# DLRM tower: bilinear field interactions followed by a three-layer MLP

A Trainium2 kernel in raw Bass, and a series of changes to it. Each change is traced through the code, then its result is given.

The batch is processed in blocks of 512 rows; GpSimd gathers embedding rows, Tensor transposes them by pairs of fields (duos), and Scalar, Vector and GpSimd split them into high and low halves in `x_stack`. During the first block the pair weights are split likewise, chunk by chunk, in the five slots of `w_ring` and stored to `w_split`; later blocks reload them from there. For each of 400 tiles Tensor multiplies weights and stacked halves into `u_ps`, Vector multiplies by `x_exact` into `prod`, and Tensor sums over the embedding dimension into `z_ps`. Scalar moves the sums to `z_sb`, and the MLP runs on them during the next block. Every engine runs its own program, and semaphores alone order the engines and DMAs.

## The inputs

The reference program's inputs, by name, type and shape:

~~~text
dense_ctx: float32 [2048, 16]
ids: int32 [2048, 40]
tbl_0: float32 [1000, 64]
tbl_1: float32 [1250, 64]
tbl_2: float32 [1000, 64]
tbl_3: float32 [12500, 64]
tbl_4: float32 [12500, 64]
tbl_5: float32 [1000, 64]
tbl_6: float32 [1000, 64]
tbl_7: float32 [1000, 64]
tbl_8: float32 [12500, 64]
tbl_9: float32 [12500, 64]
tbl_10: float32 [1000, 64]
tbl_11: float32 [125000, 64]
tbl_12: float32 [1250, 64]
tbl_13: float32 [125000, 64]
tbl_14: float32 [1000, 64]
tbl_15: float32 [1250, 64]
tbl_16: float32 [1250, 64]
tbl_17: float32 [1250, 64]
tbl_18: float32 [125000, 64]
tbl_19: float32 [12500, 64]
tbl_20: float32 [1000, 64]
tbl_21: float32 [12500, 64]
tbl_22: float32 [1250, 64]
tbl_23: float32 [1000, 64]
tbl_24: float32 [1000, 64]
tbl_25: float32 [12500, 64]
tbl_26: float32 [1000, 64]
tbl_27: float32 [1000, 64]
tbl_28: float32 [1000, 64]
tbl_29: float32 [12500, 64]
tbl_30: float32 [1000, 64]
tbl_31: float32 [1000, 64]
tbl_32: float32 [1000, 64]
tbl_33: float32 [1000, 64]
tbl_34: float32 [1000, 64]
tbl_35: float32 [1000, 64]
tbl_36: float32 [1000, 64]
tbl_37: float32 [1250, 64]
tbl_38: float32 [1250, 64]
tbl_39: float32 [1000, 64]
W_top1: float32 [796, 512]
b_top1: float32 [512]
W_top2: float32 [512, 256]
b_top2: float32 [256]
W_top3: float32 [256, 1]
L0_rec_W: float32 [780, 64, 64]
~~~

## The kernel

This version passes the check below.

~~~python
from contextlib import ExitStack
import concourse.bass as bass
import numpy as np
from concourse import mybir
ALU = mybir.AluOpType
ACT = mybir.ActivationFunctionType
F32 = mybir.dt.float32
F32R = mybir.dt.float32r
I32 = mybir.dt.int32
P = 128
FIELDS, DIM = 40, 64
DUOS = FIELDS // 2
BLOCK = 512
SUB = BLOCK // P
CHUNK = 8
W_SLOTS = 5
W_AHEAD = TAIL = 2
STACK_DUOS = 4
ROW_SLOTS = 10
U_SLOTS = 3
PROD_SLOTS = 8
LOOK = 3
LOOK_FIRST = [1] * 8 + [2] * 12
LOW_LAG = 1
VECTOR_LOWS = 12
EARLY = 3
TILES = [(i, m) for i in range(FIELDS - 2, -1, -1) for m in range(DUOS - 1, (i + 1) // 2 - 1, -1)]
NT = len(TILES)
GROUP = 8
GROUPS = NT // GROUP
PAIRS2 = NT // 2
CHUNKS = NT // CHUNK
K_GROUPS = 64 // GROUP
ZK = -(-NT // 64)
Z_LAST = NT - 64 * (ZK - 1)
DENSE_ROW = 96
FIRST_TILE = {i: min(t for t, (f, _) in enumerate(TILES) if f == i) for i in range(FIELDS - 1)}
LAST_TILE = {i: max(t for t, (f, _) in enumerate(TILES) if f == i) for i in range(FIELDS - 1)}
def pair_index(i, j):
    return i * (2 * FIELDS - i - 1) // 2 + j - i - 1
def z_place(t):
    k, r = divmod(t, 64)
    strips = 4 if k < ZK - 1 else 3
    return k, r % strips, 2 * (r // strips)
def duo_tiles_before(n):
    return n * n
def w1_rows(n_dense):
    rows = np.zeros((P, ZK), np.int32)
    for t, (i, m) in enumerate(TILES):
        k, strip, r = z_place(t)
        for par in range(2):
            j = 2 * m + par
            if j > i:
                rows[32 * strip + r + par, k] = pair_index(i, j)
    n_pairs = FIELDS * (FIELDS - 1) // 2
    rows[DENSE_ROW:DENSE_ROW + n_dense, ZK - 1] = n_pairs + np.arange(n_dense)
    return rows
def chunk_segments(c):
    out, t = [], CHUNK * c
    while t < CHUNK * (c + 1):
        i = TILES[t][0]
        n = min(LAST_TILE[i] + 1, CHUNK * (c + 1)) - t
        m_low = TILES[t + n - 1][1]
        out.append((t - CHUNK * c, i, m_low, n))
        t += n
    return out
def weight_place(t):
    c = t // CHUNK
    for pos, i, m_low, n in chunk_segments(c):
        if TILES[t][0] == i:
            return c % W_SLOTS, pos + TILES[t][1] - m_low
    raise AssertionError
WEIGHTS_AT = {}
for _c in range(CHUNKS):
    WEIGHTS_AT.setdefault(max(0, _c - W_SLOTS + 1), []).append(_c)
_dmas = [len(chunk_segments(c)) for c in range(CHUNKS)]
for _c in range(CHUNKS):
    for _pos, _i, _m, _n in chunk_segments(_c):
        if _i == 0 and _m == 0:
            _dmas[_c] += 1
RAW_DMAS = [sum(_dmas[c % 2:c + 1:2]) for c in range(CHUNKS)]
def duos_at(first):
    at = {}
    for n in range(EARLY, DUOS):
        look = LOOK if not first else LOOK_FIRST[n]
        g = max(0, duo_tiles_before(n) // GROUP - look)
        if n >= STACK_DUOS:
            g = max(g, (duo_tiles_before(n - STACK_DUOS + 1) - 1) // GROUP + 1)
        assert g <= duo_tiles_before(n) // GROUP
        at.setdefault(g, []).append(n)
    return at
LOW_AT = {}
for _n in range(VECTOR_LOWS, DUOS):
    _k = min(max(_n + 1, 4 + duo_tiles_before(_n) // 12), _n + ROW_SLOTS - 1)
    LOW_AT.setdefault(_k, []).append(_n)
GATHERS_AT = {6: [10], 7: [11], 8: [12], 9: [13], 10: [14], 11: [15], 12: [16, 17], 13: [18, 19],
              14: [0, 1], 15: [2, 3], 16: [4, 5], 17: [6], 18: [7], 19: [8, 9]}
def order_of_period(first=False, last=False):
    mlp_at = {0: ("l1", 0, -1), 2: ("l1", 1, -1), 3: ("l1", 2, -1), 4: ("l1", 3, -1),
              5: ("l2", 0, -1), 6: ("l2", 1, -1), 8: ("l3", 0, -1)}
    g1, g2 = GROUPS - 2, GROUPS - 1
    if first:
        out = [("duo", 0, 0), ("duo", 1, 0), ("duo", 2, 0)]
    else:
        out = [("duo", 0, 0), ("main", g1, -1), ("duo", 1, 0), ("sum", g1 - 1, -1), ("duo", 2, 0),
               ("main", g2, -1), ("sum", g1, -1), ("sum", g2, -1)]
    if last:
        return [ev for ev in out if ev[0] != "duo"] + [mlp_at[k] for k in sorted(mlp_at)]
    for g in range(GROUPS - TAIL):
        duos = [("duo", n, 0) for n in duos_at(first).get(g, [])]
        out += duos[:1] + [("main", g, 0)] + duos[1:]
        if not first and g in mlp_at:
            out.append(mlp_at[g])
        if g:
            out.append(("sum", g - 1, 0))
        if g == GROUPS - 10:
            out.append(("dense", 0, 0))
    return out
def is_first(b):
    return isinstance(b, int) and b == 0
def fields_of(n):
    m = DUOS - 1 - n
    return [f for f in (2 * m + 1, 2 * m) if f < FIELDS - 1]
def lows_at(order):
    at = {}
    for k, (what, n, _) in enumerate(order):
        if what == "duo":
            _, g, before = next(ev for ev in order[k:] if ev[0] == "main")
            pair = LOW_LAG
            if not before:
                pair = max(0, min(pair, (duo_tiles_before(n) - GROUP * g) // 2 - 1))
            at.setdefault((g, before, pair), []).append(n)
    return at
def turn_uses(order):
    events = [ev for ev in order if ev[0] in ("duo", "l1", "l2", "l3", "dense")]
    return {ev: u for u, ev in enumerate(events)}
def dlrm_tower(nc, dense_ctx, ids, tables, W_top1, b_top1, W_top2, b_top2, W_top3, W_pair,
               w1_row_ids, out):
    BATCH, N_DENSE = dense_ctx.shape
    H1, H2 = W_top2.shape
    M1, M2 = H1 // P, H2 // P
    NB = BATCH // BLOCK
    NS = BATCH // P
    assert M1 == 4 and M2 == 2 and GROUPS * GROUP == NT and CHUNKS * CHUNK == NT
    order_first, order_later, order_last = (order_of_period(first=True), order_of_period(),
                                            order_of_period(last=True))
    uses_first, uses_later, uses_last = map(turn_uses, (order_first, order_later, order_last))
    n_first, n_later = len(uses_first), len(uses_later)
    def moves(b, n):
        of_slot = [len(fields_of(k)) for k in range(n % STACK_DUOS, DUOS, STACK_DUOS)]
        return 2 * 16 * (sum(of_slot) * b + sum(of_slot[:n // STACK_DUOS + 1]))
    def mlp_bank(use):
        return u_ps[:, use, :] if use < 2 * U_SLOTS else turn_ps
    def turns_before(b):
        return 0 if is_first(b) else b * n_later + (n_first - n_later)
    with ExitStack() as ctx:
        def sb(name, shape, dt=F32):
            return ctx.enter_context(nc.sbuf_tensor(name, shape, dt))
        def psum(name, shape):
            return ctx.enter_context(nc.psum_tensor(name, shape, F32))
        def sem(name):
            return ctx.enter_context(nc.semaphore(name))
        u_ps = psum("u_ps", [P, 2 * U_SLOTS, BLOCK])
        z_ps = psum("z_ps", [P, BLOCK])
        turn_ps = psum("turn_ps", [P, BLOCK])
        rows = sb("rows", [P, ROW_SLOTS, SUB, P])
        x_exact = sb("x_exact", [P, DUOS, BLOCK])
        x_stack = sb("x_stack", [P, 2 * STACK_DUOS, 2, BLOCK], F32R)
        w_ring = sb("w_ring", [P, W_SLOTS, CHUNK * P], F32R)
        raw_or_h1 = sb("raw_or_h1", [P, 4, BLOCK])
        prod = sb("prod", [P, PROD_SLOTS, 2, BLOCK])
        z_sb = sb("z_sb", [P, ZK, BLOCK])
        h2_sb = sb("h2_sb", [P, M2, BLOCK])
        y_row = sb("y_row", [P, BLOCK])
        w1_sb = sb("w1_sb", [P, ZK, H1])
        w2_sb = sb("w2_sb", [P, M1, H2])
        w3_sb = sb("w3_sb", [P, M2])
        b1_sb = sb("b1_sb", [P, M1])
        b2_sb = sb("b2_sb", [P, M2])
        ident = sb("ident", [P, P])
        ones_both = sb("ones_both", [P, 62])
        ones_odd = sb("ones_odd", [P, 62])
        dense_all = sb("dense_all", [P, NS, N_DENSE])
        dense_blk = sb("dense_blk", [P, SUB, N_DENSE])
        ids_all = sb("ids_all", [P, NS, FIELDS], I32)
        ids_blk = [sb(f"ids_blk{h}", [P, SUB, FIELDS // 2], I32) for h in range(2)]
        w1_ids = sb("w1_ids", [P, ZK], I32)
        raw = raw_or_h1[0:DIM].rearrange("p a b -> p (a b)").rearrange("p (s c) -> p s c", s=2)
        h1_sb = raw_or_h1
        w_split = nc.dram_tensor("w_split", (CHUNKS, P, CHUNK * P), F32, kind="Internal").ap()
        ids_in = sem("ids_in")
        w1_ids_in = sem("w1_ids_in")
        dense_in = sem("dense_in")
        mlp_in = sem("mlp_in")
        w1_in = sem("w1_in")
        rows_in = [sem(f"rows_in{s}") for s in range(ROW_SLOTS)]
        raw_in = [sem(f"raw_in{s}") for s in range(2)]
        w_in = [sem(f"w_in{s}") for s in range(W_SLOTS)]
        w_out = [sem(f"w_out{s}") for s in range(W_SLOTS)]
        ids_copied = sem("ids_copied")
        rows_free = sem("rows_free")
        ident_zero = sem("ident_zero")
        ident_done = sem("ident_done")
        ones_zero = sem("ones_zero")
        ones_done = sem("ones_done")
        whi_done = sem("whi_done")
        wlo_done = sem("wlo_done")
        hi_done = sem("hi_done")
        lo_done = sem("lo_done")
        lo_odd_done = sem("lo_odd_done")
        dense_copied = sem("dense_copied")
        stacked = [sem(f"stacked{s}") for s in range(STACK_DUOS)]
        turned = sem("turned")
        turn_read = sem("turn_read")
        mains_done = sem("mains_done")
        prods_done = sem("prods_done")
        sums_done = sem("sums_done")
        z_read = sem("z_read")
        y_done = sem("y_done")
        y_out = sem("y_out")
        block = ctx.enter_context(nc.Block())
        @block.sync
        def _(sp):
            sp.dma_start(ids_all[:], ids.rearrange("(s p) f -> p s f", p=P)).then_inc(ids_in, 16)
            def load_raw(c):
                for pos, i, m_low, n in chunk_segments(c):
                    dst = raw[:, c % 2, pos * P:(pos + n) * P].rearrange("d (q e) -> d q e", e=DIM)
                    first, skip = 2 * m_low, 0
                    if first == i == 0:
                        sp.dma_start(dst[:, 0], W_pair[0]).then_inc(raw_in[c % 2], 16)
                        first, skip = 1, 1
                    lo = pair_index(i, first)
                    sp.dma_start(dst[:, skip:], W_pair[lo:lo + 2 * n - skip].rearrange(
                        "q d e -> d q e")).then_inc(raw_in[c % 2], 16)
            def load_small():
                sp.dma_start(w2_sb[:], W_top2.rearrange("(k p) n -> p k n", p=P)).then_inc(mlp_in, 16)
                sp.dma_start(w3_sb[:], W_top3.rearrange("(k p) o -> p (k o)", p=P),
                             allow_slow_non_contiguous=True).then_inc(mlp_in, 16)
                sp.dma_start(b1_sb[:], b_top1.rearrange("(m p) -> p m", p=P),
                             allow_slow_non_contiguous=True).then_inc(mlp_in, 16)
                sp.dma_start(b2_sb[:], b_top2.rearrange("(m p) -> p m", p=P),
                             allow_slow_non_contiguous=True).then_inc(mlp_in, 16)
                sp.dma_start(w1_ids[:], w1_row_ids).then_inc(w1_ids_in, 16)
                sp.dma_start(dense_all[:], dense_ctx.rearrange("(s p) f -> p s f", p=P)).then_inc(dense_in, 16)
            def pass_chunk(c):
                sp.wait_ge(wlo_done, c + 1)
                sp.sem_inc(w_in[c % W_SLOTS], 16)
                sp.dma_start(w_split[c], w_ring[:, c % W_SLOTS, :].bitcast(F32)).then_inc(w_out[c % W_SLOTS], 16)
                if c + 2 < CHUNKS:
                    load_raw(c + 2)
            def load_chunk(b, c):
                sp.wait_ge(mains_done, NT * b + CHUNK * (c + 1 - W_SLOTS))
                sp.dma_start(w_ring[:, c % W_SLOTS, :].bitcast(F32), w_split[c]).then_inc(w_in[c % W_SLOTS], 16)
            def move_across(b, n):
                def move(f, to_stack, from_stack):
                    own, other = (slice(0, DIM), slice(DIM, P)) if f % 2 == 0 else (slice(DIM, P), slice(0, DIM))
                    x = x_stack[:, 2 * (n % STACK_DUOS) + f % 2]
                    sp.dma_start(x[other, to_stack, :].bitcast(F32), x[own, from_stack, :].bitcast(F32)).then_inc(
                        stacked[n % STACK_DUOS], 16)
                sp.wait_ge(hi_done, DUOS * b + n + 1)
                for f in fields_of(n):
                    move(f, 1 - f % 2, f % 2)
                sp.wait_ge(lo_done, DUOS * b + n + 1)
                move(fields_of(n)[-1], 0, 1)
                if n >= 1:
                    sp.wait_ge(lo_odd_done, (DUOS - 1) * b + n)
                    move(fields_of(n)[0], 1, 0)
            def run_period(b, order):
                for what, n, before in order:
                    c = n + W_AHEAD
                    if what == "duo":
                        move_across(b, n)
                    elif what == "main" and is_first(b):
                        for split in WEIGHTS_AT.get(n + 1, []):
                            pass_chunk(split)
                    elif what == "main" and c < CHUNKS:
                        load_chunk(b + before, c)
                    elif what == "main" and order is not order_last:
                        load_chunk(b, c - CHUNKS)
            load_raw(0)
            load_raw(1)
            load_small()
            for c in WEIGHTS_AT[0]:
                pass_chunk(c)
            run_period(0, order_first)
            for s in range(W_SLOTS):
                sp.wait_ge(w_out[s], 16 * (CHUNKS // W_SLOTS))
            with sp.Fori(1, NB) as b:
                run_period(b, order_later)
        @block.gpsimd
        def _(pool):
            nc.gpsimd.memset(ident[:], 0.0).then_inc(ident_zero, 1)
            pool.wait_ge(ident_zero, 1)
            nc.gpsimd.affine_select(out=ident[:], in_=ident[:], compare_op=ALU.not_equal, fill=1.0,
                                    base=0, pattern=[[-1, P]], channel_multiplier=1).then_inc(ident_done, 1)
            def copy_ids(b, half):
                nc.gpsimd.tensor_copy(
                    ids_blk[half][:],
                    ids_all[:, bass.ds(b * SUB, SUB), (1 - half) * FIELDS // 2:(2 - half) * FIELDS // 2],
                ).then_inc(ids_copied, 1)
                pool.wait_ge(ids_copied, 2 * b + half + 1)
            def gather(n, par):
                half = n // ROW_SLOTS
                f = 2 * (DUOS - 1 - n) + par
                at = f - (1 - half) * FIELDS // 2
                for s in range(SUB):
                    nc.gpsimd.indirect_dma_start(
                        rows[:, n % ROW_SLOTS, s, par * DIM:(par + 1) * DIM], None, tables[f],
                        bass.IndirectOffsetOnAxis(ap=ids_blk[half][:, s, at:at + 1], axis=0),
                    ).then_inc(rows_in[n % ROW_SLOTS], 16)
            def low_half(b, n):
                pool.wait_ge(hi_done, DUOS * b + n + 1)
                x = x_stack[0:DIM, 2 * (n % STACK_DUOS)]
                nc.gpsimd.tensor_tensor(x[:, 1, :], x_exact[0:DIM, n, :], x[:, 0, :].bitcast(F32),
                                        ALU.subtract).then_inc(lo_done, 1)
            def gather_duo(b, n, uses_before, uses, between=()):
                half = n // ROW_SLOTS
                if n % ROW_SLOTS == 0:
                    if not is_first(b):
                        for s in range(ROW_SLOTS):
                            pool.wait_ge(rows_in[s], 2 * SUB * 16 * (2 * b + half - 1))
                    copy_ids(b, half)
                if half == 1:
                    pool.wait_ge(turned, turns_before(b) + uses["duo", n - ROW_SLOTS, 0] + 1)
                elif not is_first(b):
                    pool.wait_ge(turned, turns_before(b - 1) + uses_before["duo", n + ROW_SLOTS, 0] + 1)
                pool.sem_inc(rows_free, 1)
                gather(n, 1)
                for low in between:
                    if low == VECTOR_LOWS:
                        pool.wait_ge(lo_done, VECTOR_LOWS)
                    low_half(0, low)
                gather(n, 0)
            pool.wait_ge(ids_in, 16)
            for k in range(DUOS + ROW_SLOTS):
                if k < DUOS:
                    gather_duo(0, k, None, uses_first, LOW_AT.get(k, []))
                else:
                    gather_duo(1, k - DUOS, uses_first, None, LOW_AT.get(k, []))
                if k == DUOS + 1:
                    pool.wait_ge(w1_ids_in, 16)
                    for t in range(ZK):
                        nc.gpsimd.indirect_dma_start(
                            w1_sb[:, t, :], None, W_top1,
                            bass.IndirectOffsetOnAxis(ap=w1_ids[:, t:t + 1], axis=0)).then_inc(w1_in, 16)
            with pool.Fori(1, NB - 1) as b:
                for n in range(DUOS):
                    low_half(b, n)
                    for k in GATHERS_AT.get(n, []):
                        if k >= ROW_SLOTS:
                            gather_duo(b, k, uses_later, uses_later)
                        else:
                            gather_duo(b + 1, k, uses_later, uses_later)
            for n in range(DUOS):
                low_half(NB - 1, n)
                for k in GATHERS_AT.get(n, []):
                    if k >= ROW_SLOTS:
                        gather_duo(NB - 1, k, uses_later, uses_later)
        @block.tensor
        def _(pe):
            def turn_bank(b, use):
                if not (is_first(b) and use == 0):
                    pe.wait_ge(turn_read, turns_before(b) + use)
                return turn_ps
            def duo(b, n, use):
                bank = turn_bank(b, use)
                pe.wait_ge(rows_in[n % ROW_SLOTS], 2 * SUB * 16 * (2 * b + n // ROW_SLOTS + 1))
                for s in range(SUB):
                    op = pe.transpose(bank[:, s * P:(s + 1) * P], rows[:, n % ROW_SLOTS, s, :], ident[:])
                op.then_inc(turned, 1)
            def main(b, g):
                for t in range(GROUP * g, GROUP * g + GROUP):
                    i, m = TILES[t]
                    c = t // CHUNK
                    q = t // 2
                    if t % CHUNK == 0:
                        pe.wait_ge(w_in[c % W_SLOTS], b * (16 * CHUNKS // W_SLOTS) + 16 * (c // W_SLOTS + 1))
                    n = DUOS - 1 - i // 2
                    if t == duo_tiles_before(n):
                        pe.wait_ge(hi_done, DUOS * b + n + 1)
                        pe.wait_ge(lo_done, DUOS * b + n + 1)
                        if n >= 1:
                            pe.wait_ge(lo_odd_done, (DUOS - 1) * b + n)
                        pe.wait_ge(stacked[n % STACK_DUOS], moves(b, n))
                    if t % 2 == 0 and q >= U_SLOTS:
                        pe.wait_ge(prods_done, PAIRS2 * b + q - U_SLOTS + 1)
                    elif t % 2 == 0 and not is_first(b):
                        held = max(h for h in range(PAIRS2) if h % U_SLOTS == q)
                        pe.wait_ge(prods_done, PAIRS2 * b + held - PAIRS2 + 1)
                    slot, pos = weight_place(t)
                    w = w_ring[:, slot, pos * P:(pos + 1) * P]
                    x = x_stack[:, 2 * (n % STACK_DUOS) + i % 2]
                    u = u_ps[:, 2 * (q % U_SLOTS) + t % 2, :]
                    pe.matmul(u, w, x[:, 0, :], start=True, stop=False)
                    pe.matmul(u, w, x[:, 1, :], start=False, stop=True).then_inc(mains_done, 1)
            def sums(b, g):
                for t in range(GROUP * g, GROUP * g + GROUP):
                    i, m = TILES[t]
                    k, strip, row = z_place(t)
                    if t % 2 == 0:
                        pe.wait_ge(prods_done, PAIRS2 * b + t // 2 + 1)
                    if t == 64 * k and not (is_first(b) and k == 0):
                        pe.wait_ge(z_read, ZK * b + k)
                    ones = ones_odd if i == 2 * m else ones_both
                    strips = 4 if k < ZK - 1 else 3
                    r = t - 64 * k
                    tiles = 64 if k < ZK - 1 else Z_LAST
                    op = pe.matmul(z_ps[32 * strip:32 * strip + 32, :], ones[:, 30 - row:62 - row],
                                   prod[:, t // 2 % PROD_SLOTS, t % 2, :],
                                   start=(r < strips), stop=(r >= tiles - strips))
                op.then_inc(sums_done, 1)
            def mlp(b, ev, use):
                if b is not NB:
                    bank = turn_bank(b, use)
                else:
                    bank = mlp_bank(use)
                    if ev in (("l2", 0, -1), ("l3", 0, -1)):
                        pe.wait_ge(turn_read, turns_before(b) + use)
                if ev[0] == "l1":
                    if ev[1] == 0:
                        pe.wait_ge(w1_in, 16 * ZK)
                        pe.wait_ge(mlp_in, 64)
                    cols = slice(ev[1] * P, (ev[1] + 1) * P)
                    for k in range(ZK):
                        if ev[1] == 0 and k in (0, ZK - 1):
                            pe.wait_ge(z_read, ZK * (b - 1) + (ZK - 1 if k == 0 else ZK))
                        op = pe.matmul(bank[:], w1_sb[:, k, cols], z_sb[:, k, :], start=(k == 0), stop=(k == ZK - 1))
                elif ev[0] == "l2":
                    cols = slice(ev[1] * P, (ev[1] + 1) * P)
                    for k in range(M1):
                        op = pe.matmul(bank[:], w2_sb[:, k, cols], h1_sb[:, k, :], start=(k == 0), stop=(k == M1 - 1))
                else:
                    for k in range(M2):
                        op = pe.matmul(bank[0:1, :], w3_sb[:, k:k + 1], h2_sb[:, k, :],
                                       start=(k == 0), stop=(k == M2 - 1))
                op.then_inc(turned, 1)
            def dense(b, use):
                bank = turn_bank(b, use)
                pe.wait_ge(dense_copied, b + 1)
                for s in range(SUB):
                    op = pe.transpose(bank[0:N_DENSE, s * P:(s + 1) * P], dense_blk[:, s, :], ident[:])
                op.then_inc(turned, 1)
            def run_period(b, order, uses):
                for ev in order:
                    what, n, before = ev
                    if what == "duo":
                        duo(b, n, uses[ev])
                    elif what == "main":
                        main(b + before, n)
                    elif what == "sum":
                        sums(b + before, n)
                    elif what == "dense":
                        dense(b, uses[ev])
                    elif what in ("l1", "l2", "l3"):
                        mlp(b, ev, uses[ev])
            pe.wait_ge(ident_done, 1)
            pe.wait_ge(ones_done, 1)
            run_period(0, order_first, uses_first)
            with pe.Fori(1, NB) as b:
                run_period(b, order_later, uses_later)
            run_period(NB, order_last, uses_last)
        @block.vector
        def _(dve):
            nc.vector.memset(ones_both[:], 0.0)
            nc.vector.memset(z_sb[DENSE_ROW:P, ZK - 1, :], 0.0).then_inc(ones_zero, 1)
            nc.vector.memset(ones_odd[:], 0.0).then_inc(ones_zero, 1)
            dve.wait_ge(ones_zero, 2)
            nc.vector.memset(ones_both[0:DIM, 30:31], 1.0)
            nc.vector.memset(ones_both[DIM:P, 31:32], 1.0)
            nc.vector.memset(ones_odd[DIM:P, 31:32], 1.0).then_inc(ones_done, 1)
            def weight_low(c):
                dve.wait_ge(whi_done, c + 1)
                slot = w_ring[:, c % W_SLOTS, :]
                nc.vector.tensor_tensor(slot[DIM:P], raw[:, c % 2, :], slot[0:DIM].bitcast(F32),
                                        ALU.subtract).then_inc(wlo_done, 1)
            def low_half_even(n):
                dve.wait_ge(hi_done, n + 1)
                x = x_stack[0:DIM, 2 * (n % STACK_DUOS)]
                nc.vector.tensor_tensor(x[:, 1, :], x_exact[0:DIM, n, :], x[:, 0, :].bitcast(F32),
                                        ALU.subtract).then_inc(lo_done, 1)
            def low_half_odd(b, n):
                dve.wait_ge(hi_done, DUOS * b + n + 1)
                x = x_stack[DIM:P, 2 * (n % STACK_DUOS) + 1]
                nc.vector.tensor_tensor(x[:, 0, :], x_exact[DIM:P, n, :], x[:, 1, :].bitcast(F32),
                                        ALU.subtract).then_inc(lo_odd_done, 1)
            def products(b, q, x_ready):
                t = 2 * q
                for tt in (t, t + 1):
                    n = DUOS - 1 - TILES[tt][1]
                    if TILES[tt][0] == 2 * TILES[tt][1]:
                        dve.wait_ge(turn_read, x_ready(n))
                dve.wait_ge(mains_done, NT * b + t + 2)
                if not (is_first(b) and q < PROD_SLOTS):
                    dve.wait_ge(sums_done, GROUPS * b + (t - 2 * PROD_SLOTS) // GROUP + 1)
                n0, n1 = (DUOS - 1 - TILES[tt][1] for tt in (t, t + 1))
                bank = 2 * (q % U_SLOTS)
                if n1 == n0 + 1:
                    op = nc.vector.tensor_tensor(prod[:, q % PROD_SLOTS], u_ps[:, bank:bank + 2, :],
                                                 x_exact[:, n0:n0 + 2, :], ALU.mult)
                else:
                    nc.vector.tensor_tensor(prod[:, q % PROD_SLOTS, 0], u_ps[:, bank, :], x_exact[:, n0, :], ALU.mult)
                    op = nc.vector.tensor_tensor(prod[:, q % PROD_SLOTS, 1], u_ps[:, bank + 1, :],
                                                 x_exact[:, n1, :], ALU.mult)
                op.then_inc(prods_done, 1)
            def run_period(b, order, uses):
                lows = lows_at(order)
                for what, n, before in order:
                    def x_ready(duo):
                        return turns_before(b) + (uses["duo", duo, 0] + 1 if not before else 0)
                    if what == "main":
                        for pair in range(GROUP // 2):
                            for duo in lows.get((n, before, pair), []):
                                if is_first(b) and duo < VECTOR_LOWS:
                                    low_half_even(duo)
                                if duo >= 1:
                                    low_half_odd(b, duo)
                            products(b + before, GROUP // 2 * n + pair, x_ready)
                        if is_first(b):
                            for c in WEIGHTS_AT.get(n + 1, []):
                                weight_low(c)
            for c in WEIGHTS_AT[0]:
                weight_low(c)
            run_period(0, order_first, uses_first)
            with dve.Fori(1, NB) as b:
                run_period(b, order_later, uses_later)
            run_period(NB, order_last, uses_last)
        @block.scalar
        def _(act):
            def weight_high(c):
                act.wait_ge(raw_in[c % 2], 16 * RAW_DMAS[c])
                if c >= W_SLOTS:
                    act.wait_ge(mains_done, CHUNK * (c - W_SLOTS + 1))
                    act.wait_ge(w_out[c % W_SLOTS], 16 * (c // W_SLOTS))
                nc.scalar.copy(w_ring[0:DIM, c % W_SLOTS, :], raw[:, c % 2, :]).then_inc(whi_done, 1)
            def turn_bank(b, use):
                act.wait_ge(turned, turns_before(b) + use + 1)
                return turn_ps
            def duo(b, n, use):
                first = is_first(b)
                bank = turn_bank(b, use)
                if not first:
                    t = FIRST_TILE[0] + n
                    act.wait_ge(prods_done, PAIRS2 * (b - 1) + t // 2 + 1)
                nc.scalar.copy(x_exact[:, n, :], bank[:]).then_inc(turn_read, 1)
                if n >= STACK_DUOS:
                    act.wait_ge(mains_done, NT * b + duo_tiles_before(n - STACK_DUOS + 1))
                elif not first:
                    held = max(h for h in range(DUOS) if h % STACK_DUOS == n)
                    act.wait_ge(mains_done, NT * (b - 1) + duo_tiles_before(held + 1))
                act.wait_ge(turn_read, turns_before(b) + use + 1)
                for f in fields_of(n):
                    at, hi = (slice(0, DIM), 0) if f % 2 == 0 else (slice(DIM, P), 1)
                    x = x_stack[:, 2 * (n % STACK_DUOS) + f % 2]
                    op = nc.scalar.copy(x[at, hi, :], x_exact[at, n, :])
                op.then_inc(hi_done, 1)
            def move_z(b, k):
                act.wait_ge(sums_done, GROUPS * b + min(K_GROUPS * (k + 1), GROUPS))
                rows_used = P if k < ZK - 1 else DENSE_ROW
                nc.scalar.copy(z_sb[0:rows_used, k, :], z_ps[0:rows_used, :]).then_inc(z_read, 1)
            def mlp(b, ev, use):
                bank = turn_bank(b, use) if b is not NB else mlp_bank(use)
                if b is NB:
                    act.wait_ge(turned, turns_before(b) + use + 1)
                if ev[0] == "l1":
                    if ev[1] == 0:
                        act.wait_ge(wlo_done, CHUNKS)
                    nc.scalar.activation(h1_sb[:, ev[1], :], bank[:], ACT.Relu,
                                         bias=b1_sb[:, ev[1]:ev[1] + 1]).then_inc(turn_read, 1)
                elif ev[0] == "l2":
                    nc.scalar.activation(h2_sb[:, ev[1], :], bank[:], ACT.Relu,
                                         bias=b2_sb[:, ev[1]:ev[1] + 1]).then_inc(turn_read, 1)
                else:
                    nc.scalar.copy(y_row[0:1, :], bank[0:1, :]).then_inc(turn_read, 1)
                    act.wait_ge(turn_read, turns_before(b) + use + 1)
                    act.dma_start(out.rearrange("n o -> o n")[:, bass.ds((b - 1) * BLOCK, BLOCK)],
                                  y_row[0:1, :]).then_inc(y_out, 16)
            def dense(b, use):
                bank = turn_bank(b, use)
                if not is_first(b):
                    act.wait_ge(y_out, 16 * b)
                nc.scalar.copy(z_sb[DENSE_ROW:DENSE_ROW + N_DENSE, ZK - 1, :], bank[0:N_DENSE]).then_inc(turn_read, 1)
            def copy_dense(b):
                if not is_first(b):
                    act.wait_ge(turned, turns_before(b))
                nc.scalar.copy(dense_blk[:], dense_all[:, bass.ds(b * SUB, SUB), :]).then_inc(dense_copied, 1)
            def run_period(b, order, uses):
                for ev in order:
                    what, n, before = ev
                    if what == "duo":
                        duo(b, n, uses[ev])
                    elif what == "main":
                        if is_first(b):
                            for c in WEIGHTS_AT.get(n + 1, []):
                                weight_high(c)
                        if n == 6:
                            copy_dense(b)
                    elif what == "sum":
                        if n % K_GROUPS == K_GROUPS - 1 or n == GROUPS - 1:
                            move_z(b + before, n // K_GROUPS)
                    elif what == "dense":
                        dense(b, uses[ev])
                    else:
                        mlp(b, ev, uses[ev])
            for c in WEIGHTS_AT[0]:
                weight_high(c)
            act.wait_ge(dense_in, 16)
            act.wait_ge(mlp_in, 64)
            act.wait_ge(ones_zero, 2)
            run_period(0, order_first, uses_first)
            with act.Fori(1, NB) as b:
                run_period(b, order_later, uses_later)
            run_period(NB, order_last, uses_last)
            act.wait_ge(y_out, 16 * NB)
def kernel(**inputs):
    import concourse.bacc as bacc
    from concourse.bass_utils import run_bass_kernel_spmd
    nc = bacc.Bacc("TRN2", target_bir_lowering=False, num_devices=1)
    arrays = {}
    def dram(name, a):
        arrays[name] = np.ascontiguousarray(a)
        return nc.dram_tensor(name, a.shape, mybir.dt.from_np(arrays[name].dtype), kind="ExternalInput").ap()
    args = {k: dram("in_" + k, np.asarray(v)) for k, v in inputs.items()}
    tables = [args[f"tbl_{f}"] for f in range(FIELDS)]
    rows = dram("w1_row_ids", w1_rows(args["dense_ctx"].shape[1]))
    out = nc.dram_tensor("out_y", (args["dense_ctx"].shape[0], 1), F32, kind="ExternalOutput").ap()
    dlrm_tower(nc, args["dense_ctx"], args["ids"], tables, args["W_top1"], args["b_top1"], args["W_top2"],
               args["b_top2"], args["W_top3"], args["L0_rec_W"], rows, out)
    r = run_bass_kernel_spmd(nc, [arrays], core_ids=[0])
    return r.results[0]["out_y"]
~~~

## The check

Each version is built for the chip and then run in the instruction-level simulator with its race detector on. The run must end, and the outputs must be finite and agree with the reference within bounds. A version can fail by a data race (a PSUM bank conflict among them), a semaphore race, a deadlock, NaN or inf, wrong values, a read of memory that it has not written, or a refusal by the build. The simulator fills memory that was never written with NaN and refuses most reads of bytes that still belong to an earlier tile.

## Change 1, to the kernel above

~~~diff
--- before.py
+++ after.py
@@ -95,6 +95,9 @@
     LOW_AT.setdefault(_k, []).append(_n)
 GATHERS_AT = {6: [10], 7: [11], 8: [12], 9: [13], 10: [14], 11: [15], 12: [16, 17], 13: [18, 19],
               14: [0, 1], 15: [2, 3], 16: [4, 5], 17: [6], 18: [7], 19: [8, 9]}
+POOL_CHUNKS_AT = {21: [25], 22: [27], 23: [29], 24: [31], 25: [33], 26: [35], 27: [37, 39], 28: [41, 43, 45],
+                  29: [47], 30: [49]}
+POOL_CHUNKS = [c for k in sorted(POOL_CHUNKS_AT) for c in POOL_CHUNKS_AT[k]]
 def order_of_period(first=False, last=False):
     mlp_at = {0: ("l1", 0, -1), 2: ("l1", 1, -1), 3: ("l1", 2, -1), 4: ("l1", 3, -1),
               5: ("l2", 0, -1), 6: ("l2", 1, -1), 8: ("l3", 0, -1)}
@@ -121,7 +124,7 @@
 def fields_of(n):
     m = DUOS - 1 - n
     return [f for f in (2 * m + 1, 2 * m) if f < FIELDS - 1]
-def lows_at(order):
+def odd_lows_at(order):
     at = {}
     for k, (what, n, _) in enumerate(order):
         if what == "duo":
@@ -205,6 +208,7 @@
         ones_done = sem("ones_done")
         whi_done = sem("whi_done")
         wlo_done = sem("wlo_done")
+        wlo_pool_done = sem("wlo_pool_done")
         hi_done = sem("hi_done")
         lo_done = sem("lo_done")
         lo_odd_done = sem("lo_odd_done")
@@ -243,7 +247,10 @@
                 sp.dma_start(w1_ids[:], w1_row_ids).then_inc(w1_ids_in, 16)
                 sp.dma_start(dense_all[:], dense_ctx.rearrange("(s p) f -> p s f", p=P)).then_inc(dense_in, 16)
             def pass_chunk(c):
-                sp.wait_ge(wlo_done, c + 1)
+                if c in POOL_CHUNKS:
+                    sp.wait_ge(wlo_pool_done, POOL_CHUNKS.index(c) + 1)
+                else:
+                    sp.wait_ge(wlo_done, c + 1 - sum(k < c for k in POOL_CHUNKS))
                 sp.sem_inc(w_in[c % W_SLOTS], 16)
                 sp.dma_start(w_split[c], w_ring[:, c % W_SLOTS, :].bitcast(F32)).then_inc(w_out[c % W_SLOTS], 16)
                 if c + 2 < CHUNKS:
@@ -313,6 +320,11 @@
                 x = x_stack[0:DIM, 2 * (n % STACK_DUOS)]
                 nc.gpsimd.tensor_tensor(x[:, 1, :], x_exact[0:DIM, n, :], x[:, 0, :].bitcast(F32),
                                         ALU.subtract).then_inc(lo_done, 1)
+            def weight_low(c):
+                pool.wait_ge(whi_done, c + 1)
+                nc.gpsimd.tensor_tensor(w_ring[DIM:P, c % W_SLOTS, :], raw[:, c % 2, :],
+                                        w_ring[0:DIM, c % W_SLOTS, :].bitcast(F32),
+                                        ALU.subtract).then_inc(wlo_pool_done, 1)
             def gather_duo(b, n, uses_before, uses, between=()):
                 half = n // ROW_SLOTS
                 if n % ROW_SLOTS == 0:
@@ -333,6 +345,8 @@
                 gather(n, 0)
             pool.wait_ge(ids_in, 16)
             for k in range(DUOS + ROW_SLOTS):
+                for c in POOL_CHUNKS_AT.get(k, []):
+                    weight_low(c)
                 if k < DUOS:
                     gather_duo(0, k, None, uses_first, LOW_AT.get(k, []))
                 else:
@@ -343,6 +357,8 @@
                         nc.gpsimd.indirect_dma_start(
                             w1_sb[:, t, :], None, W_top1,
                             bass.IndirectOffsetOnAxis(ap=w1_ids[:, t:t + 1], axis=0)).then_inc(w1_in, 16)
+            for c in POOL_CHUNKS_AT[DUOS + ROW_SLOTS]:
+                weight_low(c)
             with pool.Fori(1, NB - 1) as b:
                 for n in range(DUOS):
                     low_half(b, n)
@@ -503,7 +519,7 @@
                                                  x_exact[:, n1, :], ALU.mult)
                 op.then_inc(prods_done, 1)
             def run_period(b, order, uses):
-                lows = lows_at(order)
+                lows = odd_lows_at(order)
                 for what, n, before in order:
                     def x_ready(duo):
                         return turns_before(b) + (uses["duo", duo, 0] + 1 if not before else 0)
@@ -517,7 +533,8 @@
                             products(b + before, GROUP // 2 * n + pair, x_ready)
                         if is_first(b):
                             for c in WEIGHTS_AT.get(n + 1, []):
-                                weight_low(c)
+                                if c not in POOL_CHUNKS:
+                                    weight_low(c)
             for c in WEIGHTS_AT[0]:
                 weight_low(c)
             run_period(0, order_first, uses_first)
@@ -563,7 +580,8 @@
                     act.wait_ge(turned, turns_before(b) + use + 1)
                 if ev[0] == "l1":
                     if ev[1] == 0:
-                        act.wait_ge(wlo_done, CHUNKS)
+                        act.wait_ge(wlo_done, CHUNKS - len(POOL_CHUNKS))
+                        act.wait_ge(wlo_pool_done, len(POOL_CHUNKS))
                     nc.scalar.activation(h1_sb[:, ev[1], :], bank[:], ACT.Relu,
                                          bias=b1_sb[:, ev[1]:ev[1] + 1]).then_inc(turn_read, 1)
                 elif ev[0] == "l2":
@@ -611,6 +629,15 @@
                 run_period(b, order_later, uses_later)
             run_period(NB, order_last, uses_last)
             act.wait_ge(y_out, 16 * NB)
+WEIGHTS_AT = {}
+for _c in range(CHUNKS):
+    WEIGHTS_AT.setdefault(max(0, _c - W_SLOTS + 1), []).append(_c)
+_dmas = [len(chunk_segments(c)) for c in range(CHUNKS)]
+for _c in range(CHUNKS):
+    for _pos, _i, _m, _n in chunk_segments(_c):
+        if _i == 0 and _m == 0:
+            _dmas[_c] += 1
+RAW_DMAS = [sum(_dmas[c % 2:c + 1:2]) for c in range(CHUNKS)]
 def kernel(**inputs):
     import concourse.bacc as bacc
     from concourse.bass_utils import run_bass_kernel_spmd
~~~

The change moves the low-half subtraction of thirteen odd weight chunks from Vector to GpSimd under a new semaphore `wlo_pool_done`, renames `lows_at`, and repeats the `WEIGHTS_AT` and `RAW_DMAS` computation near the end. Two things are to be checked: whether the waits in GpSimd's `weight_low`, `low_half` and `gather_duo` form no cycle with `pass_chunk`, and whether each `wlo_done` and `wlo_pool_done` threshold counts exactly the chunks it covers.

At step 20+j `gather_duo` waits for duo 10+j's transpose. For steps 21 to 29 Tensor makes it ahead of mains 13, 16, 19, 22, 26, 30, 34, 38 and 43, and by then GpSimd has split chunks up to 25, 27, 29, 31, 33, 35, 39, 45 and 47. `low_half` of duos 15 to 19 (steps 22, 25 to 28) waits for Scalar's duo, which follows weight copies needing `pass_chunk` of 27, 31, 35, 39 and 45; each is split earlier in GpSimd's list. `weight_low(c)` needs `mains_done` 8(c-4) through `weight_high`: chunk 45 needs duo 18, low in step 27; chunks 41, 37 and 33 need duos 17, 16 and 15, low in steps 26, 25 and 22. No wait points forward in GpSimd's list, so no cycle closes.

Vector increments `wlo_done` for chunks 0 to 24 and the twelve even chunks 26 to 48, 37 in all. `pass_chunk(26)` waits for 27 - 1 = 26, chunk 26's own increment; `pass_chunk(48)` waits for 49 - 12 = 37. `POOL_CHUNKS` ascends, so `index(c) + 1` is GpSimd's count. `l1` waits for 37 and 13, all 50 splits.

Verdict: it passes the check.

Result: the version passed the check.

## Change 2, to the kernel above

~~~diff
--- before.py
+++ after.py
@@ -13,7 +13,10 @@
 BLOCK = 512
 SUB = BLOCK // P
 CHUNK = 8
+HALF = CHUNK // 2
 W_SLOTS = 5
+RAW_SLOTS = 4
+SPLIT_SLOTS = 2
 W_AHEAD = TAIL = 2
 STACK_DUOS = 4
 ROW_SLOTS = 10
@@ -59,7 +62,7 @@
     out, t = [], CHUNK * c
     while t < CHUNK * (c + 1):
         i = TILES[t][0]
-        n = min(LAST_TILE[i] + 1, CHUNK * (c + 1)) - t
+        n = min(LAST_TILE[i] + 1, (t // HALF + 1) * HALF) - t
         m_low = TILES[t + n - 1][1]
         out.append((t - CHUNK * c, i, m_low, n))
         t += n
~~~

The change adds the constants `HALF`, `RAW_SLOTS` and `SPLIT_SLOTS` and makes `chunk_segments` end a segment at every half chunk as well as at a field's last tile. Two things are to be checked: whether `RAW_DMAS` counts exactly the DMAs that `load_raw` issues for the shorter segments, and whether `weight_place` returns for every tile the position at which `load_raw` placed its weights.

`load_raw` loops over `chunk_segments(c)`, one DMA per segment, with one more where `first == i == 0`. `RAW_DMAS` is built from `len(chunk_segments(c))` plus one where `_i == 0 and _m == 0`, and `first` is `2 * m_low`, so the conditions are the same. Chunk 49 becomes two segments of field 0, the second with `m_low` 0: three DMAs on both sides. The thresholds hold.

Chunk 3 holds tile 24 of field 30 and tiles 25 to 29 of field 29, with m from 19 to 15. The half boundary at tile 28 cuts field 29 into `(1, 29, 17, 3)` and `(4, 29, 15, 2)`. `weight_place` still tests only `if TILES[t][0] == i:` and returns at the first of the two. Tile 28 gets 1 + 16 - 17 = 0, field 30's columns: wrong weights, but a legal slice.

Tile 29 gets 1 + 15 - 17 = -1, so `w_ring[:, slot, pos * P:(pos + 1) * P]` runs from -128 to 0 and is empty. The first `pe.matmul` of that tile has no stationary columns for its full-height output `u`. Tile 28's fault would show only in values, whereas this one stops the instruction from being built.

Verdict: the build refuses it.

Result: the version was refused by the build.

~~~text
AssertionError: matmul output partition dimension mismatch: expected 0 (lhsT free dimension), but got 128
  line 362, in dlrm_tower: @block.tensor
  line 461, in _: run_period(0, order_first, uses_first)
  line 452, in run_period: main(b + before, n)
  line 397, in main: pe.matmul(u, w, x[:, 0, :], start=True, stop=False)
~~~

## Change 3, on top of change 1

This one passes the check and is taken as given; a later change starts from it.

~~~diff
--- before.py
+++ after.py
@@ -70,15 +70,6 @@
         if TILES[t][0] == i:
             return c % W_SLOTS, pos + TILES[t][1] - m_low
     raise AssertionError
-WEIGHTS_AT = {}
-for _c in range(CHUNKS):
-    WEIGHTS_AT.setdefault(max(0, _c - W_SLOTS + 1), []).append(_c)
-_dmas = [len(chunk_segments(c)) for c in range(CHUNKS)]
-for _c in range(CHUNKS):
-    for _pos, _i, _m, _n in chunk_segments(_c):
-        if _i == 0 and _m == 0:
-            _dmas[_c] += 1
-RAW_DMAS = [sum(_dmas[c % 2:c + 1:2]) for c in range(CHUNKS)]
 def duos_at(first):
     at = {}
     for n in range(EARLY, DUOS):
~~~

## Change 4, on top of change 3

~~~diff
--- before.py
+++ after.py
@@ -524,8 +524,7 @@
                             products(b + before, GROUP // 2 * n + pair, x_ready)
                         if is_first(b):
                             for c in WEIGHTS_AT.get(n + 1, []):
-                                if c not in POOL_CHUNKS:
-                                    weight_low(c)
+                                weight_low(c)
             for c in WEIGHTS_AT[0]:
                 weight_low(c)
             run_period(0, order_first, uses_first)
~~~

The change removes the `POOL_CHUNKS` test from Vector's first period, so that Vector calls `weight_low` for every chunk listed in `WEIGHTS_AT`. Two things are to be checked: whether each `wlo_done` threshold in `pass_chunk` is reached only after that chunk's low half is written, and whether every pair of writes to the same `w_ring` bytes by Vector and GpSimd is ordered.

Vector now runs `weight_low` for all chunks in ascending order, so increment c+1 of `wlo_done` belongs to chunk c. `pass_chunk(26)` still waits for `c + 1 - sum(k < c for k in POOL_CHUNKS)`, 27 - 1 = 26, which is chunk 25's increment. Sync's furthest other link to Vector is `pass_chunk(25)`, through GpSimd: its `low_half` of duo 14 follows `weight_high(26)`, hence `mains_done` 176, and pair 87 waited for 85 products. That reaches the first pair of group 21, while Vector writes chunk 26's low half after all four pairs. The DMA from `w_ring` slot 1 to `w_split[26]` is unordered against that write and can store chunk 21's low rows.

Chunk 25 has two writers, but the same chain puts Vector's write before GpSimd's. Chunk 27's two writers both wait only for `whi_done` 28, with no order between them: a second fault. It is met later, because its Scalar copy needs `load_raw(27)` to land and `mains_done` 184, whereas the chunk 26 store is issued right behind that load with its wait already satisfied.

Verdict: it fails with a data race.

Result: the version failed with a data race.

~~~text
RaceCondition: Single-core race (core 0)
READ(w_ring) without proper synchronization with prior op WRITE(w_ring) which is DVE instruction #153, but this READ is only synchronized with DVE instructions through #149. The current op is SDMA packets on HWDGE queue of SP (qSPDynamicHW) engines 0,1,2,3,4,5,6,7,8,9,10,11,12,13,14,15 (#138 on engine 0).
Prior Instruction I-7597 : DVE TensorTensor wait:S[whi_done]>=27 out=[dt.float32r@w_ring_set+328704:[[5120, 64], [1, 1024]]] in=[dt.float32@raw_or_h1_set:[[2048, 64], [1, 1024]], dt.float32@w_ring_set+1024:[[5120, 64], [1, 1024]]] op=AluOpType.subtract  update:S[wlo_done]++1
[cut]
~~~

## Change 5, to the kernel above

~~~diff
--- before.py
+++ after.py
@@ -13,6 +13,7 @@
 BLOCK = 512
 SUB = BLOCK // P
 CHUNK = 8
+HALF = CHUNK // 2
 W_SLOTS = 5
 W_AHEAD = TAIL = 2
 STACK_DUOS = 4
@@ -59,7 +60,7 @@
     out, t = [], CHUNK * c
     while t < CHUNK * (c + 1):
         i = TILES[t][0]
-        n = min(LAST_TILE[i] + 1, CHUNK * (c + 1)) - t
+        n = min(LAST_TILE[i] + 1, (t // HALF + 1) * HALF) - t
         m_low = TILES[t + n - 1][1]
         out.append((t - CHUNK * c, i, m_low, n))
         t += n
@@ -67,7 +68,7 @@
 def weight_place(t):
     c = t // CHUNK
     for pos, i, m_low, n in chunk_segments(c):
-        if TILES[t][0] == i:
+        if pos <= t - CHUNK * c < pos + n:
             return c % W_SLOTS, pos + TILES[t][1] - m_low
     raise AssertionError
 WEIGHTS_AT = {}
@@ -185,7 +186,7 @@
         ids_all = sb("ids_all", [P, NS, FIELDS], I32)
         ids_blk = [sb(f"ids_blk{h}", [P, SUB, FIELDS // 2], I32) for h in range(2)]
         w1_ids = sb("w1_ids", [P, ZK], I32)
-        raw = raw_or_h1[0:DIM].rearrange("p a b -> p (a b)").rearrange("p (s c) -> p s c", s=2)
+        raw, split_hi, split_lo = raw_or_h1[:, 0:2], raw_or_h1[:, 2].bitcast(F32R), raw_or_h1[:, 3].bitcast(F32R)
         h1_sb = raw_or_h1
         w_split = nc.dram_tensor("w_split", (CHUNKS, P, CHUNK * P), F32, kind="Internal").ap()
         ids_in = sem("ids_in")
@@ -196,7 +197,7 @@
         rows_in = [sem(f"rows_in{s}") for s in range(ROW_SLOTS)]
         raw_in = [sem(f"raw_in{s}") for s in range(2)]
         w_in = [sem(f"w_in{s}") for s in range(W_SLOTS)]
-        w_out = [sem(f"w_out{s}") for s in range(W_SLOTS)]
+        w_stored = sem("w_stored")
         ids_copied = sem("ids_copied")
         rows_free = sem("rows_free")
         ident_zero = sem("ident_zero")
@@ -224,7 +225,9 @@
             sp.dma_start(ids_all[:], ids.rearrange("(s p) f -> p s f", p=P)).then_inc(ids_in, 16)
             def load_raw(c):
                 for pos, i, m_low, n in chunk_segments(c):
-                    dst = raw[:, c % 2, pos * P:(pos + n) * P].rearrange("d (q e) -> d q e", e=DIM)
+                    half, at = divmod(pos, HALF)
+                    dst = raw[half * DIM:(half + 1) * DIM, c % 2, at * P:(at + n) * P].rearrange(
+                        "d (q e) -> d q e", e=DIM)
                     first, skip = 2 * m_low, 0
                     if first == i == 0:
                         sp.dma_start(dst[:, 0], W_pair[0]).then_inc(raw_in[c % 2], 16)
@@ -242,12 +245,19 @@
                              allow_slow_non_contiguous=True).then_inc(mlp_in, 16)
                 sp.dma_start(w1_ids[:], w1_row_ids).then_inc(w1_ids_in, 16)
                 sp.dma_start(dense_all[:], dense_ctx.rearrange("(s p) f -> p s f", p=P)).then_inc(dense_in, 16)
-            def pass_chunk(c):
+            def store_chunk(c):
                 sp.wait_ge(wlo_done, c + 1)
-                sp.sem_inc(w_in[c % W_SLOTS], 16)
-                sp.dma_start(w_split[c], w_ring[:, c % W_SLOTS, :].bitcast(F32)).then_inc(w_out[c % W_SLOTS], 16)
+                for half in range(2):
+                    own, cols = slice(half * DIM, (half + 1) * DIM), slice(half * HALF * P, (half + 1) * HALF * P)
+                    sp.dma_start(w_split[c, 0:DIM, cols], split_hi[own].bitcast(F32)).then_inc(w_stored, 16)
+                    sp.dma_start(w_split[c, DIM:P, cols], split_lo[own].bitcast(F32)).then_inc(w_stored, 16)
                 if c + 2 < CHUNKS:
                     load_raw(c + 2)
+            def load_first(c):
+                sp.wait_ge(w_stored, 64 * (c + 1))
+                if c >= W_SLOTS:
+                    sp.wait_ge(mains_done, CHUNK * (c + 1 - W_SLOTS))
+                sp.dma_start(w_ring[:, c % W_SLOTS, :].bitcast(F32), w_split[c]).then_inc(w_in[c % W_SLOTS], 16)
             def load_chunk(b, c):
                 sp.wait_ge(mains_done, NT * b + CHUNK * (c + 1 - W_SLOTS))
                 sp.dma_start(w_ring[:, c % W_SLOTS, :].bitcast(F32), w_split[c]).then_inc(w_in[c % W_SLOTS], 16)
@@ -272,7 +282,9 @@
                         move_across(b, n)
                     elif what == "main" and is_first(b):
                         for split in WEIGHTS_AT.get(n + 1, []):
-                            pass_chunk(split)
+                            store_chunk(split)
+                        if n + W_SLOTS - 1 < CHUNKS:
+                            load_first(n + W_SLOTS - 1)
                     elif what == "main" and c < CHUNKS:
                         load_chunk(b + before, c)
                     elif what == "main" and order is not order_last:
@@ -281,10 +293,11 @@
             load_raw(1)
             load_small()
             for c in WEIGHTS_AT[0]:
-                pass_chunk(c)
+                store_chunk(c)
+                if c >= 1:
+                    load_first(c - 1)
             run_period(0, order_first)
-            for s in range(W_SLOTS):
-                sp.wait_ge(w_out[s], 16 * (CHUNKS // W_SLOTS))
+            sp.wait_ge(w_stored, 64 * CHUNKS)
             with sp.Fori(1, NB) as b:
                 run_period(b, order_later)
         @block.gpsimd
@@ -470,8 +483,7 @@
             nc.vector.memset(ones_odd[DIM:P, 31:32], 1.0).then_inc(ones_done, 1)
             def weight_low(c):
                 dve.wait_ge(whi_done, c + 1)
-                slot = w_ring[:, c % W_SLOTS, :]
-                nc.vector.tensor_tensor(slot[DIM:P], raw[:, c % 2, :], slot[0:DIM].bitcast(F32),
+                nc.vector.tensor_tensor(split_lo, raw[:, c % 2], split_hi.bitcast(F32),
                                         ALU.subtract).then_inc(wlo_done, 1)
             def low_half_even(n):
                 dve.wait_ge(hi_done, n + 1)
@@ -528,10 +540,9 @@
         def _(act):
             def weight_high(c):
                 act.wait_ge(raw_in[c % 2], 16 * RAW_DMAS[c])
-                if c >= W_SLOTS:
-                    act.wait_ge(mains_done, CHUNK * (c - W_SLOTS + 1))
-                    act.wait_ge(w_out[c % W_SLOTS], 16 * (c // W_SLOTS))
-                nc.scalar.copy(w_ring[0:DIM, c % W_SLOTS, :], raw[:, c % 2, :]).then_inc(whi_done, 1)
+                if c >= 1:
+                    act.wait_ge(w_stored, 64 * c)
+                nc.scalar.copy(split_hi, raw[:, c % 2]).then_inc(whi_done, 1)
             def turn_bank(b, use):
                 act.wait_ge(turned, turns_before(b) + use + 1)
                 return turn_ps
@@ -563,7 +574,7 @@
                     act.wait_ge(turned, turns_before(b) + use + 1)
                 if ev[0] == "l1":
                     if ev[1] == 0:
-                        act.wait_ge(wlo_done, CHUNKS)
+                        act.wait_ge(w_stored, 64 * CHUNKS)
                     nc.scalar.activation(h1_sb[:, ev[1], :], bank[:], ACT.Relu,
                                          bias=b1_sb[:, ev[1]:ev[1] + 1]).then_inc(turn_read, 1)
                 elif ev[0] == "l2":
~~~

The change splits first-period weights in half-chunk staging buffers inside `raw_or_h1`, stores them to `w_split`, and loads `w_ring` from there with `load_first`. Two things are to be checked: whether `w_stored` and `wlo_done` order every reuse of `split_hi`, `split_lo` and `raw`, including as `h1_sb`, and whether `load_first` fills each `w_ring` slot after its store and last matmul, without a cycle of waits.

`store_chunk(c)` issues four DMAs of 16, so 64 increments per chunk. `weight_high(c)` waits for `w_stored` 64c before overwriting `split_hi`; chunk c's own stores need `wlo_done` c+1, so none can enter that count, and all earlier stores have landed. `weight_low(c)` follows `whi_done`, which frees `split_lo` too. `load_raw(c + 2)` stands behind `wlo_done` c+1, after both reads of `raw[:, c % 2]`. `l1` waits for 64 · 50 = 3200 before `h1_sb` covers the buffers.

`load_first(c)` waits for 64(c+1), exact for the same reason, and from chunk 5 for `mains_done` 8(c-4), the last matmul on the slot's former chunk. Loads 0 to 3 precede the period and 4 to 49 fall at mains 0 to 45, one `w_in` step each. At main n, `store_chunk(n+5)` needs Vector past group n, whose chunk was loaded at main n-4; `weight_high(n+5)` needs a raw load from main n-2 and stores through main n-1. No wait points forward. `weight_place` selects by `pos <= t - CHUNK * c < pos + n`, so the split segments resolve.

Verdict: it passes the check.

Result: the version passed the check.

## Change 6, to the kernel above

~~~diff
--- before.py
+++ after.py
@@ -13,6 +13,7 @@
 BLOCK = 512
 SUB = BLOCK // P
 CHUNK = 8
+HALF = CHUNK // 2
 W_SLOTS = 5
 W_AHEAD = TAIL = 2
 STACK_DUOS = 4
@@ -59,7 +60,7 @@
     out, t = [], CHUNK * c
     while t < CHUNK * (c + 1):
         i = TILES[t][0]
-        n = min(LAST_TILE[i] + 1, CHUNK * (c + 1)) - t
+        n = min(LAST_TILE[i] + 1, (t // HALF + 1) * HALF) - t
         m_low = TILES[t + n - 1][1]
         out.append((t - CHUNK * c, i, m_low, n))
         t += n
~~~

The change adds the constant `HALF` and bounds each segment of `chunk_segments` by the next half-chunk boundary instead of the chunk's end. Two things are to be checked: whether the position that `weight_place` computes for a tile is where `load_raw` puts that tile's weights, and whether the `raw_in` thresholds in `RAW_DMAS` match the DMAs issued for the new segments.

Chunk 3 holds tiles 24 to 31. Tile 24 is the last of field 30, and tiles 25 to 29 are field 29 with m = 19, 18, 17, 16, 15. The new bound `(t // HALF + 1) * HALF` is 28 there, so field 29 is loaded as `(1, 29, 17, 3)` and `(4, 29, 15, 2)`; `load_raw` puts tile 28 at position 5 and tile 29 at position 4.

`weight_place` returns from the first segment whose field matches, for tiles 28 and 29 `(1, 29, 17, 3)`. Tile 28 gets 1 + 16 - 17 = 0, tile 24's columns, which is wrong but still a full slice. Tile 29 gets 1 + 15 - 17 = -1, and `pos * P:(pos + 1) * P` becomes -128:0, an empty range. In `main` of group 3, `pe.matmul(u, w, x[:, 0, :], start=True, stop=False)` then has a stationary operand without columns for the full 128 partitions of `u`. The wrong weights of tile 28 would appear only in a run; the empty operand already fails while instructions are built.

`RAW_DMAS` and `load_raw` both loop over `chunk_segments` and add one DMA for field 0 at m 0, so the `raw_in` thresholds follow the new segments.

Verdict: the build refuses it.

Result: the version was refused by the build.

~~~text
AssertionError: matmul output partition dimension mismatch: expected 0 (lhsT free dimension), but got 128
  line 360, in dlrm_tower: @block.tensor
  line 459, in _: run_period(0, order_first, uses_first)
  line 450, in run_period: main(b + before, n)
  line 395, in main: pe.matmul(u, w, x[:, 0, :], start=True, stop=False)
~~~

## Change 7, on top of change 5

~~~diff
--- before.py
+++ after.py
@@ -483,7 +483,8 @@
             nc.vector.memset(ones_odd[DIM:P, 31:32], 1.0).then_inc(ones_done, 1)
             def weight_low(c):
                 dve.wait_ge(whi_done, c + 1)
-                nc.vector.tensor_tensor(split_lo, raw[:, c % 2], split_hi.bitcast(F32),
+                slot = w_ring[:, c % W_SLOTS, :]
+                nc.vector.tensor_tensor(slot[DIM:P], raw[:, c % 2, :], slot[0:DIM].bitcast(F32),
                                         ALU.subtract).then_inc(wlo_done, 1)
             def low_half_even(n):
                 dve.wait_ge(hi_done, n + 1)
~~~

The change makes Vector's `weight_low` take its high half from `w_ring` and write its result to `w_ring`, in place of `split_hi` and `split_lo`. Two things are to be checked: whether `raw[:, c % 2, :]` and the two `slot` operands agree in shape and hold the same chunk's data, and whether `split_lo` is written before `store_chunk` sends it to `w_split`.

In the version it starts from, `raw` is `raw_or_h1[:, 0:2]`, so `raw[:, c % 2, :]` spans all 128 partitions with 512 columns: one half chunk in partitions 0 to 63, the other in 64 to 127. `slot` is `w_ring[:, c % W_SLOTS, :]` with 1024 columns, and both `slot[DIM:P]` and `slot[0:DIM]` take 64 partitions. The element counts agree, 128 · 512 against 64 · 1024, but a Vector instruction works partition by partition, so output and first input must cover equally many. They do not, and `nc.vector.tensor_tensor(slot[DIM:P], raw[:, c % 2, :], slot[0:DIM].bitcast(F32),` cannot be built, already for chunk 0 in the loop over `WEIGHTS_AT[0]`.

The contents fail as well. Scalar's high half goes to `split_hi`, and `load_first(c)` fills `w_ring` only after `w_stored` 64(c+1), so `slot[0:DIM]` does not hold chunk c when Vector reads it. `split_lo` has lost its only writer before `store_chunk` sends it to `w_split`; `h1_sb` touches those bytes only after `w_stored` 3200. That read of unwritten memory belongs to execution, and the mismatched partitions are met earlier, while the program is built.

Verdict: the build refuses it.

Result: the version was refused by the build.

~~~text
AssertionError: tensor_tensor partition size mismatch: AP[0] has 64 partitions, AP[1] has 128 partitions
  line 638, in kernel: dlrm_tower(nc, args["dense_ctx"], args["ids"], tables, args["W_top1"], args["b_top1"], args["W_top2"],
  line 475, in dlrm_tower: @block.vector
  line 535, in _: weight_low(c)
  line 487, in weight_low: nc.vector.tensor_tensor(slot[DIM:P], raw[:, c % 2, :], slot[0:DIM].bitcast(F32),
~~~
